# A change to a kernel

A Trainium2 kernel in raw Bass. Each change is traced through the code before it is run; then its result is given, and at the end why.

## The inputs

From the reference program:

~~~python
kernel_name = 'mk_conv_attn_hybrid_d2_conv_nhwc384_r4_0fae6f'
~~~

The reference program's inputs, by name, type and shape:

~~~text
x: float32 [8, 32, 32, 96]
L0_conv_qkv_w: float32 [96, 288]
L0_conv_qkv_b: float32 [288]
L0_conv_proj_w: float32 [96, 96]
L0_conv_proj_b: float32 [96]
L0_conv_rel_pos_h: float32 [63, 16]
L0_conv_rel_pos_w: float32 [63, 16]
L1_attn_w_attn: float32 [96, 288]
L1_attn_w_proj: float32 [96, 96]
L1_ffn_gate_w: float32 [96, 4]
L1_ffn_gate_b: float32 [4]
L1_ffn_w1: float32 [4, 96, 384]
L1_ffn_b1: float32 [4, 384]
L1_ffn_w2: float32 [4, 384, 96]
L1_ffn_b2: float32 [4, 96]
~~~

## The kernel

This version passes the check below. Parts that the changes do not touch are left out, as marked.

~~~python
from contextlib import ExitStack
import concourse.bass as bass
from concourse import mybir
F32 = mybir.dt.float32
F32R = mybir.dt.float32r
BF16 = mybir.dt.bfloat16
ALU = mybir.AluOpType
ACT = mybir.ActivationFunctionType
AX = mybir.AxisListType.X
B, HS, WS, C = 8, 32, 32, 96
T = HS * WS
NH, HD = 6, 16
P = 128
NT = T // P
HALF = 512
NC = T // HALF
PAIRS = NH // 2
NE, HID = 4, 384
HJ = HID // P
GROUP = C // 32
SCALE = HD ** -0.5
BIG = 1.0e30
WIN = 2 * HS - 1
GN_EPS, LN_EPS, GATE_EPS = 1e-5, 1e-5, 1e-9
REL_STEP = 4
REL_FILLS = HS // REL_STEP
ATT_FILLS = NH * NT
Q_SLOTS = (0, 0, 1, 1, 0, 2)
K_SLOTS = (0, 1, 0, 1, 2, 0)
C_ID, C_GRP, C_TIE, C_S1, C_S2, C_END = 0, 128, 224, 240, 241, 242
STAGES = ("p_gn", "p_qkv0", "gn", "attn1", "p_rel", "lead", "turn", "attn0", "qkv0", "attn0b", "norm", "mix")
LEAD = 8
QKV_AT = 2 * NT + 2
def max_cols(layer, t, kc):
    return max(0, min(HALF, (t + 1) * P - kc * HALF)) if layer else HALF
def max_steps(layer, heads):
    return [(h, t, kc) for h in heads for t in range(NT) for kc in range(NC) if max_cols(layer, t, kc)]
MAX_STEPS = {"attn0": max_steps(0, range(2, NH)), "attn1": max_steps(1, range(2, NH)), "lead": max_steps(0, range(2))}
PER_PAIR = [len(MAX_STEPS[s]) // (PAIRS - 1) for s in ("attn0", "attn1")]
LEAD_EARLY = 8
MAXES = [("max", i) for i in range(2 * NT)]
MIX = ([("val0", 0), ("val0", 1)] + [("rel", g) for g in range(6)]
       + [("ln", 0), ("gate", 0), ("up", 0), ("up", 1), ("den", 0), ("down", 0), ("up", 2), ("rel", 6), ("down", 1), ("res", 0),
          ("up", 3), ("down", 2), ("rel", 7), ("up", 4), ("down", 3), ("nrm", 0), ("back", 0), ("up", 5), ("down", 4),
          ("up", 6), ("tr", 0), ("down", 5), ("up", 7), ("qk", 0), ("qk", 1), ("down", 6), ("val", 0), ("lev", 0), ("val", 1),
          ("back", 1), ("up", 8), ("down", 7), ("up", 9), ("down", 8), ("up", 10), ("back", 2), ("down", 9)]
       + MAXES[:2] + [("up", 11)] + MAXES[2:4] + [("down", 10)] + MAXES[4:6] + [("down", 11)] + MAXES[6:8] + [("back", 3)]
       + MAXES[8:])
def there(stage, kind):
    if stage in ("p_gn", "p_qkv0", "p_rel"):
        return kind == "first"
    if stage in ("gn", "qkv0", "rel"):
        return kind in ("first", "second", "body")
    if stage in ("attn1", "turn", "norm", "a"):
        return kind != "first"
    return kind != "last"
def parts(kind):
    return [p for p in ("rel", "a", "next_mix") if there(p, kind)]
def part_of(what):
    return "a" if what[0] in ("up", "down", "back", "gate") else "rel" if what[0] in ("rel", "val0") else "next_mix"
def steps(stage, kind):
    return [x for x in MIX if part_of(x) in parts(kind)]
def fills(stage, kind):
    return [x for x in steps(stage, kind) if x[0] in ("up", "rel", "max", "res", "tr", "qk", "val", "val0")]
def by_act(what):
    return what[0] in ("up", "tr", "val", "val0")
_ATT = {"attn0": 1, "attn1": 1}
_PROJ = {"norm": 1, "next_mix": 1}
_DEN = {"turn": 1, "next_mix": 1}
_GN = {"p_gn": 1, "gn": 1}
_QKV0 = {"p_qkv0": 1, "qkv0": 1}
_LEVELS = {"p_qkv0": 2, "qkv0": 2, "next_mix": 2}
_NORMS = {**_GN, **_PROJ}
INCS = {
    "xt_in": {"gn": 16}, "x0_in": {"attn0": 16}, "out_done": {"a": 16},
    "gstat": _GN, "xnt_gn": _GN,
    "var_ready": _NORMS, "ln_var": _NORMS, "rs0": _NORMS,
    "t_full": {"p_qkv0": 4, "attn1": ATT_FILLS, "p_rel": REL_FILLS, "attn0": QKV_AT, "qkv0": 2,
               "attn0b": ATT_FILLS - QKV_AT, "rel": REL_FILLS + 2, "a": NE * HJ, "next_mix": 6 + 2 * NT},
    "s_full": {**{s: len(m) for s, m in MAX_STEPS.items()}, "norm": 4, "a": 2 * NE},
    "m_full": {"attn1": PAIRS, "lead": 1, "attn0": PAIRS - 1, "a": 1},
    "gsum_full": _GN, "gsum_free": _GN,
    "y_full": {"a": NE},
    "o_free": {s: PAIRS for s in _ATT},
    "lvl1": _LEVELS, "lvl2": _LEVELS, "lvl3": {"p_qkv0": 2, "qkv0": 2, "next_mix": 1},
    "lvl3_k1": {"next_mix": 1}, "wide3": {"p_qkv0": 2, "qkv0": 2},
    "spill_q": {"p_qkv0": 32, "qkv0": 32, "next_mix": 16}, "spill_k": {"p_qkv0": 32, "qkv0": 32, "next_mix": 16},
    "qr_in": {"p_qkv0": 96, "qkv0": 96}, "ab_in": {"p_qkv0": 384, "qkv0": 384},
    "l1_in": {"next_mix": 192}, "l1_first": {"next_mix": 192},
    "rel_lead": {"p_rel": 2 * REL_FILLS, "rel": 2 * REL_FILLS},
    "rowmax": {"attn1": PAIRS - 1, "lead": 1, "attn0": PAIRS - 1},
    "negmax_in": {"attn1": 16 * PAIRS, "lead": 16, "attn0": 16 * (PAIRS - 1)},
    "p_used": {s: ATT_FILLS for s in _ATT},
    "h_used": {"a": NE * (HJ - 1)},
    "au_in": {s: 128 * PAIRS for s in _ATT},
    "lnl": _DEN, "il0": _DEN, "att_ready": _DEN, "xn_tok_ready": _PROJ,
    "gate_max_ready": {"a": 1}, "gate_exp_ready": {"a": 1},
    "pool_chain": {"turn": 4},
    "dve_chain": {"p_gn": 8, "gn": 8, "norm": 8, "a": 12, "next_mix": 10},
}
for _r in "tsmy":
    INCS[f"{_r}_free"] = dict(INCS[f"{_r}_full"])
INCS["ta_free"] = {"p_qkv0": 2, "rel": 2, "a": NE * HJ, "next_mix": 3}
INCS["r_free"] = {"qkv0": 2}
INCS["t_free"] |= {"p_qkv0": 2, "qkv0": 0, "rel": REL_FILLS, "a": 0, "next_mix": 3 + 2 * NT}
START = 2
def kind_of(it):
    if it is None:
        return "first"
    return "body" if not isinstance(it, int) else {0: "second", B - 2: "pre"}.get(it, "last")
def incs(sem, stage, kind):
    table = INCS[sem]
    if stage == "mix":
        return sum(table.get(p, 0) for p in parts(kind))
    return table.get(stage, 0) if there(stage, kind) else 0
def before(sem, stage, kind):
    return sum(incs(sem, s, kind) for s in STAGES[:STAGES.index(stage)])
def total(sem, kind):
    return before(sem, "mix", kind) + incs(sem, "mix", kind)
PER = {s: total(s, "body") for s in INCS}
def upto(sem, it, stage, n):
    kind = kind_of(it)
    here = START + before(sem, stage, kind) + n
    if it is None:
        return here
    here += total(sem, "first")
    if kind == "second":
        return here
    if kind == "last":
        return here + total(sem, "second") + (B - 3) * PER[sem] + total(sem, "pre")
    return it * PER[sem] + (total(sem, "second") - PER[sem] + here)
def att_t(layer, n):
    return ("attn0b", n - QKV_AT) if layer == 0 and n >= QKV_AT else (f"attn{layer}", n)
def att_m(layer, p):
    return ("attn1", p) if layer else ("attn0", p - 1) if p else ("lead", 0)
def next_layer0(it):
    return kind_of(it) in ("first", "second", "body")
def next_lead(it):
    return kind_of(it) != "last"
def t_slot(stage, n):
    return n % 2
def s_bank(stage, n):
    return n % 2
def q_from(layer, kt):
    return kt * P if layer else 0
def build(nc, x_tok, x_t, consts, hots, masks, w_qkv0, b_qkv0, w_p0, b_p0, rel_h, rel_w, w_qkv1, w_p1, gate_w, gate_b,
          w1, b1, w2, b2, out):
    with ExitStack() as ctx:
        def sb(name, shape, dt=F32):
            return ctx.enter_context(nc.sbuf_tensor(name, shape, dt))
        def ps(name, shape):
            return ctx.enter_context(nc.psum_tensor(name, shape, F32))
        sems = {n: ctx.enter_context(nc.semaphore(n)) for n in INCS}
# ... lines 154 to 193 left out
        t_free, r_free = sems["t_free"], sems["r_free"]
        s_free = sems["s_free"]
        m_free = sems["m_free"]
        y_free = sems["y_free"]
        const_in = ctx.enter_context(nc.semaphore("const_in"))
        setup = ctx.enter_context(nc.semaphore("setup"))
        first_x = ctx.enter_context(nc.semaphore("first_x"))
# ... lines 201 to 260 left out
        scr = nc.dram_tensor("scr", [C, 2, 3, T], BF16).ap()
        scr32 = nc.dram_tensor("scr32", [C, 4, T], F32).ap()
        scr_d = scr.rearrange("(h d) s l t -> d s l h t", d=HD)
        scr1 = nc.dram_tensor("scr1", [C, 2, 3, T], BF16).ap()
# ... lines 265 to 283 left out
            def fill_slots(dst, src_d, s, slots, heads, done):
                for n, l in enumerate(slots):
                    sp.dma_start(dst[n * HD:(n + 1) * HD, heads, :], src_d[:, s, l, heads]).then_inc(done, 16)
            def gather(it, layer, p):
                sp.wait_ge(o_free, upto("o_free", it, f"attn{layer}", p + 1))
                for hh in range(2):
                    for c in range(NC):
                        h, j = 2 * p + hh, 32 * (2 * hh + c)
                        rows, cols = slice(h * HD, (h + 1) * HD), slice(c * HALF, (c + 1) * HALF)
                        sp.dma_start(au[rows, cols], ot[j:j + HD, p, :]).then_inc(au_in, 16)
                        sp.dma_start(lb[rows, cols], ot[j + HD:j + 2 * HD, p, :]).then_inc(au_in, 16)
            def spill_levels(it, st):
                sp.wait_ge(lvl3, upto("lvl3", it, st, 1))
                sp.dma_start(scr[:, 0], split[:, 0]).then_inc(spill_q, 16)
                sp.wait_ge(lvl3, upto("lvl3", it, st, 2))
                sp.dma_start(scr[:, 1], split[:, 1]).then_inc(spill_k, 16)
                sp.wait_ge(spill_q, upto("spill_q", it, st, 16))
                fill_slots(qr, scr_d, 0, Q_SLOTS, slice(0, NH), qr_in)
            def spill_wide(it, st):
                sp.wait_ge(wide3, upto("wide3", it, st, 1))
                sp.dma_start(scr32[:, 0:2], qb_raw[0:C, 0:2, :]).then_inc(spill_q, 16)
                sp.wait_ge(wide3, upto("wide3", it, st, 2))
                sp.dma_start(scr32[:, 2:4], qb_raw[0:C, 2:4, :]).then_inc(spill_k, 16)
                sp.wait_ge(spill_q, upto("spill_q", it, st, 32))
                sp.wait_ge(spill_k, upto("spill_k", it, st, 32))
            def operands0(heads):
                fill_slots(qa, scr_d, 0, Q_SLOTS[:4], heads, ab_in)
                fill_slots(ka, scr_d, 1, K_SLOTS[:4], heads, ab_in)
                for n in range(2):
                    rows = slice(64 + n * HD, 64 + (n + 1) * HD)
                    sp.dma_start(qb_raw[rows, heads, :], scr32_d[:, n, heads]).then_inc(ab_in, 16)
                    sp.dma_start(kb_raw[rows, heads, :], scr32_d[:, 3 - n, heads]).then_inc(ab_in, 16)
            def slots1(it):
                sp.wait_ge(lvl3, upto("lvl3", it, "mix", 1))
                sp.dma_start(scr1[:, 0], split[:, 0]).then_inc(spill_q, 16)
                sp.wait_ge(lvl3_k1, upto("lvl3_k1", it, "mix", 1))
                sp.dma_start(scr1[:, 1], split[:, 1]).then_inc(spill_k, 16)
                sp.wait_ge(spill_q, upto("spill_q", it, "mix", 16))
                fill_slots(qr, scr1_d, 0, Q_SLOTS, slice(0, 2), l1_first)
                sp.wait_ge(spill_k, upto("spill_k", it, "mix", 16))
                fill_slots(kr, scr1_d, 1, K_SLOTS, slice(0, 2), l1_first)
                fill_slots(qr, scr1_d, 0, Q_SLOTS, slice(2, NH), l1_in)
                fill_slots(kr, scr1_d, 1, K_SLOTS, slice(2, NH), l1_in)
            def load_x(row):
                sp.dma_start(xg[0:C, :], x_t[row]).then_inc(xt_in, 16)
            def attention1(it):
                if next_layer0(it):
                    load_x(it + 2)
                for p in range(PAIRS):
                    gather(it, 1, p)
# ... lines 334 to 347 left out
            def store(it, row):
                sp.wait_ge(y_free, upto("y_free", it, "mix", NE))
                sp.dma_start(out[row], x2[:, :, :]).then_inc(out_done, 16)
# ... lines 351 to 374 left out
        def _(pe):
            mm = nc.tensor.matmul
            def take_t(it, stage, n):
                pe.wait_ge(t_free, upto("t_free", it, stage, n - 1))
                return psT[:, t_slot(stage, n), :]
            def take_mixed(it, stage, what):
                all_fills = fills(stage, kind_of(it))
                n = all_fills.index(what)
                until = all_fills[:n - 1] if n >= 2 else []
                act = len([x for x in until if by_act(x)])
                if until and by_act(until[-1]):
                    pe.wait_ge(ta_free, upto("ta_free", it, stage, act))
                else:
                    pe.wait_ge(t_free, upto("t_free", it, stage, len(until) - act))
                return psT[:, t_slot(stage, n), :]
            def qk(layer, o, s):
                k, w, x = C + 1 - layer, wqkv[layer], (xg, xnt)[layer]
                for c in range(NC):
                    last = mm(o[0:C, c * HALF:(c + 1) * HALF], w[0:k, s * C:(s + 1) * C],
                              x[0:k, c * HALF:(c + 1) * HALF], start=True, stop=True)
                last.then_inc(t_full, 1)
            def val(layer, o, half):
                k, w, x = C + 1 - layer, wqkv[layer], (xg, xnt)[layer]
                for i in range(4):
                    t = 4 * half + i
                    last = mm(o[:, i * C:(i + 1) * C], x[0:k, t * P:(t + 1) * P], w[0:k, 2 * C:3 * C],
                              start=True, stop=True)
                last.then_inc(t_full, 1)
            def bias(o, g):
                q_cols = qr[0:C, :, :].rearrange("c h (a b) -> c h a b", b=WS)
                for i in range(REL_STEP):
                    r = REL_STEP * g + i
                    window = slice(HS - 1 - r, 2 * HS - 1 - r)
                    mm(o[0:HS, 256 * i:256 * i + NH * WS], relt[:, 0, window], qr[0:C, :, r * WS:(r + 1) * WS],
                       start=True, stop=True)
                    last = mm(o[HS:2 * HS, 256 * i:256 * i + NH * HS], relt[:, 1, window], q_cols[:, :, :, r],
                              start=True, stop=True)
                last.then_inc(t_full, 1)
            def max_scores(it, st, fill):
                h, t, kc = MAX_STEPS[st][fill]
                layer = 1 if st == "attn1" else 0
                n = max_cols(layer, t, kc)
                pe.wait_ge(s_free, upto("s_free", it, st, fill - 1))
                bank = psS[:, s_bank(st, fill), :]
                q, k, rows = ((qa, ka, P), (qr, kr, C))[layer]
# ... lines 420 to 425 left out
            def transpose_max(it, layer, p):
                ms, n = att_m(layer, p)
                if layer == 1 and p == 0:
                    pe.wait_ge(t_free, upto("t_free", it, ms, 0))
                else:
                    pe.wait_ge(rowmax, upto("rowmax", it, ms, p if layer else n + 1))
                pe.wait_ge(m_free, upto("m_free", it, ms, n))
                mm(psM[0:2 * NT, 0:P], mrow[:, p % 2, :], ident, is_transpose=True, start=True,
                   stop=True).then_inc(m_full, 1)
# ... lines 435 to 459 left out
                    if kt == 0:
                        pe.wait_ge(o_free, upto("o_free", it, st, p))
                    for hh in range(2):
                        ts, n = att_t(layer, (p * NT + kt) * 2 + hh)
                        pe.wait_ge(t_free, upto("t_free", it, ts, n + 1))
                        for c in range(NC):
                            a, j = max(q0, c * HALF), 32 * (2 * hh + c)
                            if a >= (c + 1) * HALF:
                                continue
                            end = NT if layer == 0 else (c + 1) * HALF // P
                            last = mm(psO[j:j + 2 * HD, a - c * HALF:HALF], v[:, kt, 2 * p + hh, :],
                                      probs[:, (2 * kt + hh) % 4, a:(c + 1) * HALF], start=kt == 0, stop=kt == end - 1)
                        last.then_inc(p_used, 1)
                n = PER_PAIR[layer]
                lead = layer == 1 and next_lead(it)
                if layer == 1:
                    pe.wait_ge(y_free, upto("y_free", it, st, 0))
                    transpose_max(it, 1, 0)
                    pe.wait_ge(l1_in, upto("l1_in", it, "attn1", 0))
                    for fill in range(LEAD):
                        max_scores(it, st, fill)
                for p in range(PAIRS):
                    next_q = layer == 0 and p == 1 and next_layer0(it)
                    skip = LEAD if layer == 1 and p == 0 else 0
                    ahead = [(st, f) for f in range(p * n + skip, (p + 1) * n)] if p + 1 < PAIRS else []
                    if lead and p:
                        early = range(LEAD_EARLY) if p == 1 else range(LEAD_EARLY, len(MAX_STEPS["lead"]))
                        ahead += [("lead", f) for f in early]
                    points, sent = [0], [0]
                    def between():
                        points[0] += 1
                        until = min(len(ahead), len(ahead) * points[0] // (5 * (NT - 2)))
                        for stage, fill in ahead[sent[0]:until]:
                            if stage == "lead" and fill == 0:
                                pe.wait_ge(ab_in, upto("ab_in", it, "lead", 0))
                            max_scores(it, stage, fill)
                        sent[0] = until
                    if layer == 0:
                        pe.wait_ge(negmax_in, upto("negmax_in", it, st, 16 * p))
                    else:
                        pe.wait_ge(negmax_in, upto("negmax_in", it, st, 16 * (p + 1)))
                    for kt in range(NT):
                        for hh in range(2):
                            scores(p, kt, hh, between)
                        if kt >= 1:
                            values(p, kt - 1)
                        between()
                        if kt == 0 and next_q:
                            next_qkv(it, "qkv0")
                        if kt == 0 and layer == 1 and p == 1 and next_layer0(it):
                            group_means(it, "gn")
                        if kt == NT - 2 and p + 1 < PAIRS:
                            transpose_max(it, layer, p + 1)
                        elif kt == NT - 2 and lead:
                            transpose_max(it, 0, 0)
                        if layer == 0 and p == PAIRS - 1 and it is not None:
                            if kt == 1:
                                res_norm(it)
                            elif kt == NT - 2:
                                tr_norm(it)
                    values(p, NT - 1)
            def res_norm(it):
                pe.wait_ge(att_ready, upto("att_ready", it, "turn", 1))
                for b in range(NC):
                    pe.wait_ge(s_free, upto("s_free", it, "norm", b - 1))
                    for i in range(4):
                        t = 4 * b + i
                        last = mm(psS[:, b, i * C:(i + 1) * C], att[0:C, t * P:(t + 1) * P], wp[1][:, :], start=True,
                                  stop=True)
                    last.then_inc(s_full, 1)
            def tr_norm(it):
                pe.wait_ge(xn_tok_ready, upto("xn_tok_ready", it, "norm", 1))
                for b in range(NC):
                    pe.wait_ge(s_free, upto("s_free", it, "norm", b + 1))
                    for i in range(4):
                        last = mm(psS[0:C, b, i * P:(i + 1) * P], xn_tok[:, 4 * b + i, :], ident, is_transpose=True,
                                  start=True, stop=True)
                    last.then_inc(s_full, 1)
            def res(it, stage, layer):
                k = C + 1 - layer
                pe.wait_ge(att_ready, upto("att_ready", it, stage, 1))
                o = take_mixed(it, stage, ("res", layer))
                for t in range(NT):
                    a = (t // 4) * HALF + (t % 4) * C
                    last = mm(o[:, a:a + C], att[0:k, t * P:(t + 1) * P], wp[layer][0:k, :], start=True, stop=True)
                last.then_inc(t_full, 1)
            def tr(it, stage, layer):
                pe.wait_ge(xn_tok_ready, upto("xn_tok_ready", it, stage, 1))
                o = take_mixed(it, stage, ("tr", layer))
                for t in range(NT):
                    last = mm(o[0:C, t * P:(t + 1) * P], xn_tok[:, t, :], ident, is_transpose=True, start=True,
                              stop=True)
                last.then_inc(t_full, 1)
            def gate_scores(it):
                pe.wait_ge(s_free, upto("s_free", it, "mix", 0))
                pe.wait_ge(m_free, upto("m_free", it, "mix", 0))
                for t in range(NT):
                    last = mm(psM[:, t * NE:(t + 1) * NE], xf[:, t * P:(t + 1) * P], gw[:, :], start=True, stop=True)
                last.then_inc(m_full, 1)
            def up(it, stage, n):
                o, (x, j) = take_mixed(it, stage, ("up", n)), divmod(n, HJ)
                a = x * HID + j * P
                for c in range(NC):
                    last = mm(o[:, c * HALF:(c + 1) * HALF], w1s[:, a:a + P], xf[:, c * HALF:(c + 1) * HALF],
                              start=True, stop=True)
                last.then_inc(t_full, 1)
            def down(it, stage, n):
                x, j = divmod(n, HJ)
                if j == 0:
                    pe.wait_ge(s_free, upto("s_free", it, stage, 2 * x))
                fs = fills(stage, kind_of(it))
                written = len([f for f in fs[:fs.index(("up", n)) + 1] if by_act(f)])
                pe.wait_ge(ta_free, upto("ta_free", it, stage, written))
                for c in range(NC):
                    last = mm(psS[0:C, c, :], w2s[:, n, :], hbuf[:, n % 4, c * HALF:(c + 1) * HALF], start=j == 0,
                              stop=j == HJ - 1)
                    if j == HJ - 1:
                        last.then_inc(s_full, 1)
                    elif c == NC - 1:
                        last.then_inc(h_used, 1)
            def back(it, stage, x):
                i = x
                pe.wait_ge(s_free, upto("s_free", it, stage, 2 * i + 2))
                pe.wait_ge(y_free, upto("y_free", it, stage, i))
                if i == 0:
                    pe.wait_ge(m_free, upto("m_free", it, stage, 1))
                    pe.wait_ge(o_free, upto("o_free", it, stage, 0))
                for t in range(NT):
                    last = mm(psOM[:, t // 4, (t % 4) * C:(t % 4 + 1) * C], yt[:, t * P:(t + 1) * P],
                              ident[0:C, 0:C], is_transpose=True, start=True, stop=True)
                last.then_inc(y_full, 1)
            def first_maxima(it, stage, i):
                o, (h, t) = take_mixed(it, stage, ("max", i)), divmod(i, NT)
                q, k, rows, layer = qr, kr, C, 1
                for c in range(NC):
                    n = max_cols(layer, t, c)
                    if not n:
                        continue
                    diagonal = layer == 1 and n < HALF or (t + 1) * P == (c + 1) * HALF and layer == 1
                    last = mm(o[:, c * HALF:c * HALF + n], q[0:rows, h, t * P:(t + 1) * P],
                              k[0:rows, h, c * HALF:c * HALF + n], start=True, stop=not diagonal)
                    if diagonal:
                        last = mm(o[:, c * HALF + n - P:c * HALF + n], ident_b[:, :], mask_q[:, :], start=False,
                                  stop=True)
                last.then_inc(t_full, 1)
            def mix(it):
                for what, n in steps("mix", kind_of(it)):
                    if what == "gate":
                        gate_scores(it)
                    elif what == "val0":
                        val(0, take_mixed(it, "mix", (what, n)), n)
                    elif what == "rel":
                        if n == 0:
                            pe.wait_ge(qr_in, upto("qr_in", it, "mix", 0))
                        bias(take_mixed(it, "mix", (what, n)), n)
                    elif what == "up":
                        up(it, "mix", n)
                    elif what == "down":
                        down(it, "mix", n)
                    elif what == "back":
                        back(it, "mix", n)
                    elif what == "res":
                        res(it, "mix", n)
                    elif what == "tr":
                        tr(it, "mix", n)
                    elif what == "qk":
                        if n == 0:
                            fs = fills("mix", kind_of(it))
                            written = len([f for f in fs[:fs.index(("tr", 0)) + 1] if by_act(f)])
                            pe.wait_ge(ta_free, upto("ta_free", it, "mix", written))
                        qk(1, take_mixed(it, "mix", ("qk", n)), n)
                    elif what == "val":
                        val(1, take_mixed(it, "mix", ("val", n)), n)
                    elif what == "max":
                        if n == 0:
                            pe.wait_ge(l1_first, upto("l1_first", it, "mix", 192))
                        first_maxima(it, "mix", n)
            def group_means(it, st):
                pe.wait_ge(gstat, upto("gstat", it, st, 1))
                mm(psM[0:C, 256:258], group, gst[:, :], start=True, stop=True).then_inc(gsum_full, 1)
            def next_qkv(it, st):
                pe.wait_ge(xnt_gn, upto("xnt_gn", it, "gn" if st == "qkv0" else "p_gn", 1))
                for s in range(2):
                    qk(0, take_t(it, st, s), s)
                if st == "p_qkv0":
                    for b in range(2):
                        val(0, take_t(it, st, 2 + b), b)
                    pe.wait_ge(ta_free, upto("ta_free", it, st, 2))
            def prologue():
                group_means(None, "p_gn")
                next_qkv(None, "p_qkv0")
                pe.wait_ge(qr_in, upto("qr_in", None, "p_rel", 0))
                for g in range(REL_FILLS):
                    bias(take_t(None, "p_rel", g), g)
                group_means(None, "gn")
                pe.wait_ge(ab_in, upto("ab_in", None, "lead", 0))
                pe.wait_ge(t_free, upto("t_free", None, "lead", 0))
                for fill in range(len(MAX_STEPS["lead"])):
                    max_scores(None, "lead", fill)
                transpose_max(None, 0, 0)
            pe.wait_ge(const_in, 16 * len(loads))
# ... lines 661 to 678 left out
        def rel_views(dst, base, g, o):
            o = o.rearrange("p (i r) -> p i r", r=256)[:, :, 0:NH * HS]
            r = slice(REL_STEP * g, REL_STEP * (g + 1))
            return ((dst[base:base + HS].rearrange("p h (a b) -> p a h b", b=WS)[:, r],
                     o[0:HS].rearrange("p i (h b) -> p i h b", h=NH)),
                    (dst[base + HS:base + 2 * HS].rearrange("p h (a b) -> p h a b", b=WS)[:, :, :, r],
                     o[HS:2 * HS].rearrange("p i (h a) -> p h a i", h=NH)))
        @block.scalar
        def _(act):
            A = nc.scalar.activation
            def rstd_guess(it, stage, v, lnv, y):
                act.wait_ge(var_ready, upto("var_ready", it, stage, 1))
                A(lnv, v, ACT.Ln).then_inc(ln_var, 1)
                act.wait_ge(ln_var, upto("ln_var", it, stage, 1))
                A(y, lnv, ACT.Exp, scale=-0.5).then_inc(rs0, 1)
            def exp_table():
                nc.scalar.preload_act_table_set("natural_log_exp_and_others")
            def levels_a(it, stage, layer, s):
                n = s if layer == 0 else fills(stage, kind_of(it)).index(("qk", s))
                if s == 0:
                    act.wait_ge(spill_q, upto("spill_q", it, stage, 0))
                    act.wait_ge(spill_k, upto("spill_k", it, stage, 0))
                act.wait_ge(t_full, upto("t_full", it, stage, n + 1))
                A(split[:, s, 0, :], psT[0:C, t_slot(stage, n), :], ACT.Copy, scale=(1.0, SCALE)[s]).then_inc(lvl1, 1)
            def keep_values(it, stage, layer, b):
                n = 2 + b if stage == "p_qkv0" else fills(stage, kind_of(it)).index(("val" if layer else "val0", b))
                act.wait_ge(t_full, upto("t_full", it, stage, n + 1))
                A(vs[layer][:, 4 * b:4 * b + 4, :, 0:HD],
                  psT[:, t_slot(stage, n), 0:4 * C].rearrange("p (t h d) -> p t h d", t=4, h=NH),
                  ACT.Copy).then_inc(ta_free, 1)
            def levels_b(it, stage, layer, s):
                if stage == "qkv0":
                    act.wait_ge(r_free, upto("r_free", it, stage, s + 1))
                else:
                    freed = s + 1
                    if layer == 1:
                        fs = fills(stage, kind_of(it))
                        freed = len([f for f in fs[:fs.index(("qk", s)) + 1] if not by_act(f)])
                    act.wait_ge(t_free, upto("t_free", it, stage, freed))
                A(split[:, s, 1, :], res_of[s][0:C, :], ACT.Copy).then_inc(lvl2, 1)
            def levels_c(it, stage, s):
                act.wait_ge(lvl1, upto("lvl1", it, stage, s + 1))
                A(wide[:, 2 * s, :], split[:, s, 0, :], ACT.Copy)
                act.wait_ge(lvl3, upto("lvl3", it, stage, s + 1))
                A(wide[:, 2 * s + 1, :], split[:, s, 2, :], ACT.Copy).then_inc(wide3, 1)
            def neg_max(it, layer, p):
                ms, n = att_m(layer, p)
                act.wait_ge(m_full, upto("m_full", it, ms, n + 1))
                act.wait_ge(negmax_in, upto("negmax_in", it, ms, 16 * max(p - 1, 0) if layer else 0))
                A(negm[layer][:, p % 2, :], psM[0:2 * NT, 0:P], ACT.Copy, scale=-1.0).then_inc(m_free, 1)
                act.wait_ge(m_free, upto("m_free", it, ms, n + 1))
                row = (qb_raw, qr)[layer][C:C + 1, 2 * p:2 * p + 2, :]
                act.dma_start(row.rearrange("o h (t q) -> o (h t) q", q=P),
                              negm_raw[layer][:, p % 2, :]).then_inc(negmax_in, 16)
            def attention(it, layer):
                st = f"attn{layer}"
                def evacuate(p):
                    if layer == 0 and p == 0 and it is not None:
                        act.wait_ge(att_ready, upto("att_ready", it, "attn0", 0))
                    act.wait_ge(p_used, upto("p_used", it, st, 2 * NT * (p + 1)))
                    act.wait_ge(au_in, upto("au_in", it, st, 0))
                    A(ot[:, p, :], psO, ACT.Copy).then_inc(o_free, 1)
                if layer == 1:
                    neg_max(it, 1, 0)
                    exp_table()
                for p in range(PAIRS):
                    next_q = layer == 0 and next_layer0(it)
                    for kt in range(NT):
                        for hh in range(2):
                            n = (p * NT + kt) * 2 + hh
                            ts, m = att_t(layer, n)
                            act.wait_ge(t_full, upto("t_full", it, ts, m + 1))
                            act.wait_ge(p_used, upto("p_used", it, st, max(n - 3, 0)))
                            q0 = q_from(layer, kt)
                            A(probs[:, n % 4, q0:T], psT[:, t_slot(ts, m), q0:T], ACT.Exp).then_inc(t_free, 1)
                        if kt == 0 and p >= 1:
                            evacuate(p - 1)
                        if next_q and p == 1 and kt == 0:
                            for s in range(2):
                                levels_a(it, "qkv0", 0, s)
                        if kt == NT - 2 and p + 1 < PAIRS:
                            neg_max(it, layer, p + 1)
                        elif kt == NT - 2 and layer == 1 and next_lead(it):
                            neg_max(it, 0, 0)
                        if kt == 2 and p == 1 and layer == 1 and next_layer0(it):
                            rstd_guess(it, "gn", gm[:, 3:4], gm[:, 4:5], gm[:, 5:6])
                        if kt == 2 and p == 0 and layer == 0 and it is not None:
                            den(it, "turn")
                        if layer == 0 and p == PAIRS - 1 and it is not None and kt == 2:
                            rstd_guess(it, "norm", sm[:, 5, :], sm[:, 6, :], sm[:, 7, :])
                        if next_q and p == 1 and kt in (1, 2):
                            levels_b(it, "qkv0", 0, kt - 1)
                        if next_q and p == 1 and kt == 4:
                            levels_c(it, "qkv0", 0)
                        if next_q and p == 2 and kt == 1:
                            levels_c(it, "qkv0", 1)
                evacuate(PAIRS - 1)
            def den(it, stage):
                act.wait_ge(au_in, upto("au_in", it, stage, 0))
                act.wait_ge(lvl3, upto("lvl3", it, stage, 0))
                A(il[:, :], lb[:, :], ACT.Ln).then_inc(lnl, 1)
                act.wait_ge(lnl, upto("lnl", it, stage, 1))
                A(il[:, :], il[:, :], ACT.Exp, scale=-1.0).then_inc(il0, 1)
            def rel(it, stage, g, fill):
                if g == 0:
                    act.wait_ge(spill_q, upto("spill_q", it, stage, 0))
                    act.wait_ge(spill_k, upto("spill_k", it, stage, 0))
                act.wait_ge(t_full, upto("t_full", it, stage, fill + 1))
                rows, cols = rel_views(qa, 64, g, psT[:, t_slot(stage, fill), :])
                A(rows[0], rows[1], ACT.Copy).then_inc(rel_lead, 1)
                A(cols[0], cols[1], ACT.Copy).then_inc(rel_lead, 1)
            def tr(it, stage, layer):
                n = fills(stage, kind_of(it)).index(("tr", layer))
                act.wait_ge(t_full, upto("t_full", it, stage, n + 1))
                A(xnt[0:C, :], psT[0:C, t_slot(stage, n), :], ACT.Copy).then_inc(ta_free, 1)
            def gelu(it, stage, n):
                fill = fills(stage, kind_of(it)).index(("up", n))
                used = n - 4
                done = used // HJ
                if done >= 0 and used % HJ == HJ - 1:
                    act.wait_ge(s_full, upto("s_full", it, stage, 2 * (done + 1)))
                elif done >= 0:
                    act.wait_ge(h_used, upto("h_used", it, stage, (HJ - 1) * done + used % HJ + 1))
                act.wait_ge(t_full, upto("t_full", it, stage, fill + 1))
                A(hbuf[:, n % 4, :], psT[:, t_slot(stage, fill), :], ACT.Gelu).then_inc(ta_free, 1)
            def expert_out(it, stage, x):
                i = x
                act.wait_ge(y_full, upto("y_full", it, stage, i))
                for c in range(NC):
                    act.wait_ge(s_full, upto("s_full", it, stage, 2 * i + c + 1))
                    A(yt[:, c * HALF:(c + 1) * HALF], psS[0:C, c, :], ACT.Identity,
                      bias=b2s[:, x:x + 1]).then_inc(s_free, 1)
            def mix(it):
                for what, n in steps("mix", kind_of(it)):
                    if what == "gate":
                        act.wait_ge(gate_max_ready, upto("gate_max_ready", it, "mix", 1))
                        A(g4[:, 1], g4[:, 0], ACT.Exp).then_inc(gate_exp_ready, 1)
                    elif what == "val0":
                        keep_values(it, "mix", 0, n)
                    elif what == "rel":
                        rel(it, "mix", n, fills("mix", kind_of(it)).index((what, n)))
                    elif what == "up":
                        gelu(it, "mix", n)
                    elif what == "down" and n % HJ == HJ - 1:
                        expert_out(it, "mix", n // HJ)
                    elif what == "ln":
                        den(it, "mix")
                    elif what == "nrm":
                        exp_table()
                        rstd_guess(it, "mix", sm[:, 5, :], sm[:, 6, :], sm[:, 7, :])
                    elif what == "tr":
                        tr(it, "mix", n)
                    elif what == "qk":
                        levels_a(it, "mix", 1, n)
                    elif what == "val":
                        keep_values(it, "mix", 1, n)
                    elif what == "lev":
                        for s in range(2):
                            levels_b(it, "mix", 1, s)
            act.wait_ge(const_in, 16 * len(loads))
            act.wait_ge(setup, n_setup)
            exp_table()
            rstd_guess(None, "p_gn", gm[:, 3:4], gm[:, 4:5], gm[:, 5:6])
            for s in range(2):
                levels_a(None, "p_qkv0", 0, s)
            for b in range(2):
                keep_values(None, "p_qkv0", 0, b)
            for s in range(2):
                levels_b(None, "p_qkv0", 0, s)
            for s in range(2):
                levels_c(None, "p_qkv0", s)
            for g in range(REL_FILLS):
                rel(None, "p_rel", g, g)
            rstd_guess(None, "gn", gm[:, 3:4], gm[:, 4:5], gm[:, 5:6])
            neg_max(None, 0, 0)
            attention(None, 0)
            mix(None)
            attention(0, 1)
            attention(0, 0)
            mix(0)
            with act.Fori(1, B - 2) as it:
                attention(it, 1)
                attention(it, 0)
                mix(it)
            attention(B - 2, 1)
            attention(B - 2, 0)
            mix(B - 2)
            attention(B - 1, 1)
            den(B - 1, "turn")
            rstd_guess(B - 1, "norm", sm[:, 5, :], sm[:, 6, :], sm[:, 7, :])
            mix(B - 1)
        @block.gpsimd
        def _(pool):
            def level3(it, stage):
                for s in range(1 if stage == "mix" else 2):
                    pool.wait_ge(lvl2, upto("lvl2", it, stage, s + 1))
                    nc.gpsimd.tensor_tensor(split[:, s, 2, :], res_of[s][0:C, :], split[:, s, 1, :],
                                            ALU.subtract).then_inc(lvl3, 1)
            def den(it):
                g = nc.gpsimd
                pool.wait_ge(il0, upto("il0", it, "turn", 1))
                g.tensor_tensor(lb[:, :], lb[:, :], il[:, :], ALU.mult).then_inc(pool_chain, 1)
                pool.wait_ge(pool_chain, upto("pool_chain", it, "turn", 1))
                g.tensor_tensor(lb[:, :], lb[:, :], il[:, :], ALU.mult).then_inc(pool_chain, 1)
                g.tensor_tensor(att[0:C, :], il[:, :], il[:, :], ALU.add).then_inc(pool_chain, 1)
                pool.wait_ge(pool_chain, upto("pool_chain", it, "turn", 3))
                g.tensor_tensor(il[:, :], att[0:C, :], lb[:, :], ALU.subtract).then_inc(pool_chain, 1)
                pool.wait_ge(pool_chain, upto("pool_chain", it, "turn", 4))
                g.tensor_tensor(att[0:C, :], il[:, :], au[:, :], ALU.mult).then_inc(att_ready, 1)
            level3(None, "p_qkv0")
            level3(None, "qkv0")
            level3(None, "mix")
            den(0)
            level3(0, "qkv0")
            level3(0, "mix")
            with pool.Fori(1, B - 2) as it:
                den(it)
                level3(it, "qkv0")
                level3(it, "mix")
            den(B - 2)
            level3(B - 2, "mix")
            den(B - 1)
        @block.vector
        def _(dve):
            V = nc.vector
            done = [0]
            def ready(ins):
                done[0] += 1
                ins.then_inc(setup, 1)
                dve.wait_ge(setup, done[0])
            dve.wait_ge(const_in, 16 * len(loads))
            hot = resid[0:2 * HS, :]
            ready(V.tensor_copy(ident_b[:, :], ident))
            ready(V.tensor_copy(mask_q[:, :], probs[:, 0, 0:P]))
            ready(V.tensor_copy(mask_k[:, :], probs[:, 0, P:2 * P]))
            for h in range(NH):
                ready(V.tensor_copy(ka[64:128, h, :], hot))
                ready(V.tensor_copy(kb[0:64, h, :], hot))
            for ones in (kr[C:C + 1, :, :], kb[C:C + 1, :, :].bitcast(F32), xnt[C:C + 1, :],
                         xg[C:C + 1, :], xf[C:C + 1, :], att[C:C + 1, :],
                         vs[0][:, :, :, HD:2 * HD], vs[1][:, :, :, HD:2 * HD]):
                ready(V.memset(ones, 1.0))
            ready(V.memset(mx[0][:, :, :, :], -BIG))
            ready(V.memset(mx[1][:, :, :, :], -BIG))
            ready(V.tensor_copy(rell[:, :, :], relf[:, :, :]))
            ready(V.scalar_tensor_tensor(out=relr[:, :, :], in0=rell[:, :, :], scalar=cst[0:C, C_S1:C_S1 + 1],
                                         in1=relf[:, :, :], op0=ALU.mult, op1=ALU.add))
# ... lines 926 to 932 left out
            def link(it, stage, ins):
                key = (kind_of(it), stage)
                count[key] = count.get(key, 0) + 1
                ins.then_inc(dve_chain, 1)
                dve.wait_ge(dve_chain, upto("dve_chain", it, stage, count[key]))
            def newton(it, stage, v, y, tmp, out):
                dve.wait_ge(rs0, upto("rs0", it, stage, 1))
                link(it, stage, V.tensor_tensor(tmp, y, y, ALU.mult))
                link(it, stage, V.tensor_tensor(tmp, tmp, v, ALU.mult))
                link(it, stage, V.tensor_scalar(tmp, tmp, -0.5, 1.5, ALU.mult, ALU.add))
                link(it, stage, V.tensor_tensor(out, y, tmp, ALU.mult))
# ... lines 944 to 959 left out
            def group_var(it, st):
                dve.wait_ge(gsum_full, upto("gsum_full", it, st, 1))
                V.tensor_scalar(gm[:, 0:2], psM[0:C, 256:258], 0.25, None, ALU.mult).then_inc(gsum_free, 1)
                dve.wait_ge(gsum_free, upto("gsum_free", it, st, 1))
                link(it, st, V.scalar_tensor_tensor(out=gm[:, 2:3], in0=gm[:, 0:1], scalar=gm[:, 0:1], in1=gm[:, 1:2],
                                                op0=ALU.mult, op1=ALU.subtract))
                V.tensor_scalar(gm[:, 3:4], gm[:, 2:3], -1.0, GN_EPS, ALU.mult, ALU.add).then_inc(var_ready, 1)
            def group_norm(it, st):
                newton(it, st, gm[:, 3:4], gm[:, 5:6], gm[:, 6:7], gm[:, 7:8])
                V.tensor_scalar(xg[0:C, :], xg[0:C, :], gm[:, 0:1], gm[:, 7:8], ALU.subtract,
                                ALU.mult).then_inc(xnt_gn, 1)
            def residual(it, stage, layer, s):
                n = s if layer == 0 else fills(stage, kind_of(it)).index(("qk", s))
                dve.wait_ge(lvl1, upto("lvl1", it, stage, s + 1))
                if layer == 0 and s == 1:
                    dve.wait_ge(att_ready, upto("att_ready", it, stage, 0))
                V.scalar_tensor_tensor(out=res_of[s][0:C, :], in0=psT[0:C, t_slot(stage, n), :],
                                       scalar=(1.0, SCALE)[s], in1=split[:, s, 0, :], op0=ALU.mult,
                                       op1=ALU.subtract).then_inc(r_free if stage == "qkv0" else t_free, 1)
            def maxima(it, st, fills):
                layer = 1 if st == "attn1" else 0
                for fill in fills:
# ... lines 982 to 984 left out
                    V.reduce_max(mx[layer][:, p % 2, (h % 2) * NT + t, kc:kc + 1],
                                 psS[:, s_bank(st, fill), 0:max_cols(layer, t, kc)], AX).then_inc(s_free, 1)
                    if (fill + 1) % PER_PAIR[layer] == 0:
                        dve.wait_ge(s_free, upto("s_free", it, st, fill + 1))
                        dve.wait_ge(m_full, upto("m_full", it, st, max(p - 1, 0)))
                        V.tensor_tensor(mrow[:, p % 2, :], mx[layer][:, p % 2, :, 0], mx[layer][:, p % 2, :, 1],
                                        ALU.max).then_inc(rowmax, 1)
            def den(it, st):
                dve.wait_ge(il0, upto("il0", it, st, 1))
                link(it, st, V.tensor_tensor(lb[:, :], lb[:, :], il[:, :], ALU.mult))
                link(it, st, V.scalar_tensor_tensor(out=il[:, :], in0=lb[:, :], scalar=2.0, in1=il[:, :],
                                                op0=ALU.subtract, op1=ALU.mult))
                V.scalar_tensor_tensor(out=att[0:C, :], in0=il[:, :], scalar=-1.0, in1=au[:, :], op0=ALU.mult,
                                       op1=ALU.mult).then_inc(att_ready, 1)
            def res(it, st, layer):
                old, new = ((x0, x1), (x1, x2))[layer]
                new_b, old_b = (x[:, :, :].rearrange("p (b t) c -> p b (t c)", b=NC) for x in (new, old))
                if layer == 0:
                    dve.wait_ge(x0_in, upto("x0_in", it, st, 0))
                    n = fills(st, kind_of(it)).index(("res", layer))
                    dve.wait_ge(t_full, upto("t_full", it, st, n + 1))
                    o = psT[:, t_slot(st, n), :].rearrange("p (b r) -> p b r", b=NC)[:, :, 0:4 * C]
# ... lines 1007 to 1009 left out
                else:
                    dve.wait_ge(out_done, upto("out_done", it, st, 0))
                    for b in range(NC):
                        dve.wait_ge(s_full, upto("s_full", it, st, b + 1))
                        V.tensor_tensor(new_b[:, b], psS[:, b, 0:4 * C], old_b[:, b], ALU.add).then_inc(s_free, 1)
                    dve.wait_ge(s_free, upto("s_free", it, st, 2))
                for t in range(NT):
                    ins = V.bn_stats(st6[:, t, :], new[:, t, :])
# ... lines 1018 to 1027 left out
                V.tensor_scalar(sm[:, 5, :], sm[:, 4, :], LN_EPS, None, ALU.add).then_inc(var_ready, 1)
            def nrm(it, st, layer):
                new = (x1, x2)[layer]
                newton(it, st, sm[:, 5, :], sm[:, 7, :], sm[:, 9, :], sm[:, 10, :])
                for t in range(NT):
                    ins = V.tensor_scalar(xn_tok[:, t, :], new[:, t, :], sm[:, 8, t:t + 1], sm[:, 10, t:t + 1],
                                          ALU.subtract, ALU.mult)
                ins.then_inc(xn_tok_ready, 1)
# ... lines 1036 to 1039 left out
                def over(row):
                    return row.unsqueeze(2).to_broadcast([P, NT, NE])
# ... lines 1042 to 1062 left out
            def first_maxima(it, st, n):
                fill = fills(st, kind_of(it)).index(("max", n))
                cols = (n % NT + 1) * P
                if n == 0:
                    dve.wait_ge(m_full, upto("m_full", it, st, 0))
                dve.wait_ge(t_full, upto("t_full", it, st, fill + 1))
                V.reduce_max(mrow[:, 0, n:n + 1], psT[:, t_slot(st, fill), 0:cols], AX).then_inc(t_free, 1)
            def expert_add(it, stage, x):
                i = x
                dve.wait_ge(y_full, upto("y_full", it, stage, i + 1))
                dve.wait_ge(y_free, upto("y_free", it, stage, i))
                for t in range(NT):
                    y = psOM[:, t // 4, (t % 4) * C:(t % 4 + 1) * C]
                    ins = V.scalar_tensor_tensor(out=x2[:, t, :], in0=y, scalar=g4[:, 0, t, x:x + 1],
                                                 in1=x2[:, t, :], op0=ALU.mult, op1=ALU.add)
                ins.then_inc(y_free, 1)
            def norm(it):
                res(it, "norm", 1)
                nrm(it, "norm", 1)
                for b in range(NC):
                    dve.wait_ge(s_full, upto("s_full", it, "norm", 2 + b + 1))
                    V.tensor_copy(xf[0:C, b * HALF:(b + 1) * HALF], psS[0:C, b, :]).then_inc(s_free, 1)
            def rel(it, stage, g, fill):
                o = psT[:, t_slot(stage, fill), :]
                views = zip(rel_views(qa, 64, g, o), rel_views(qb, 0, g, o))
                for i, (lead, rest) in enumerate(views):
                    dve.wait_ge(rel_lead, upto("rel_lead", it, stage, 2 * g + i + 1))
                    ins = V.tensor_tensor(rest[0], rest[1], lead[0], ALU.subtract)
                ins.then_inc(t_free, 1)
            def mix(it):
                st = "mix"
                for what, n in steps(st, kind_of(it)):
                    if what == "gate":
                        gates(it)
                        dve.wait_ge(m_free, upto("m_free", it, st, 1))
                    elif what == "rel":
                        rel(it, st, n, fills(st, kind_of(it)).index((what, n)))
                    elif what == "back":
                        expert_add(it, st, n)
                    elif what == "den":
                        den(it, st)
                    elif what == "res":
                        res(it, st, n)
                    elif what == "nrm":
                        nrm(it, st, n)
                    elif what == "qk":
                        residual(it, st, 1, n)
                    elif what == "lev":
                        dve.wait_ge(lvl2, upto("lvl2", it, st, 2))
                        V.tensor_tensor(split[:, 1, 2, :], res_of[1][0:C, :], split[:, 1, 1, :],
# ... lines 1113 to 1129 left out
            def attention0(it):
                per = PER_PAIR[0]
                if next_layer0(it):
                    ahead = per + per * 5 // (5 * (NT - 2))
                    maxima(it, "attn0", range(ahead))
                    for s in range(2):
                        residual(it, "qkv0", 0, s)
                    maxima(it, "attn0", range(ahead, 2 * per))
                else:
                    maxima(it, "attn0", range(2 * per))
# ... lines 1140 to 1144 left out
            for g in range(REL_FILLS):
                rel(None, "p_rel", g, g)
            group_stats(None, "gn")
            group_var(None, "gn")
# ... lines 1149 to 1182 left out
def _hots(np):
    key = np.arange(T)
    return np.concatenate([key[None, :] // WS == np.arange(HS)[:, None],
                           key[None, :] % WS == np.arange(WS)[:, None]]).astype(np.float32)
def _masks(np):
    i, j = np.arange(P)[:, None], np.arange(P)[None, :]
    return np.concatenate([np.where(j > i, -BIG, 0), np.where(i > j, -BIG, 0)], 1).astype(np.float32)
def kernel(x, L0_conv_qkv_w, L0_conv_qkv_b, L0_conv_proj_w, L0_conv_proj_b, L0_conv_rel_pos_h, L0_conv_rel_pos_w,
# ... lines 1191 to 1194 left out
    def table(r):
        return np.tile(np.asarray(r)[::-1].T, (len(K_SLOTS), 1))
# ... lines 1197 to 1211 left out
    args = [nc.dram_tensor(n, a.shape, mybir.dt.from_np(a.dtype), kind="ExternalInput").ap()
            for n, a in arrays.items()]
    out = nc.dram_tensor("out", (B, P, NT, C), F32, kind="ExternalOutput").ap()
# ... lines 1215 to 1219 left out
~~~

## The check

Each version is built for the chip and then run in the instruction-level simulator with its race detector on. The run must end, and the outputs must be finite and agree with the reference within bounds. A version can fail by a data race, a semaphore race, a deadlock, NaN or inf, wrong values, a read of memory that it has not written, or a refusal by the build. The simulator fills memory that was never written with NaN and refuses most reads of bytes that still belong to an earlier tile.

## Change 1, to the kernel above

~~~diff
--- before.py
+++ after.py
@@ -39,13 +39,13 @@
 PER_PAIR = [len(MAX_STEPS[s]) // (PAIRS - 1) for s in ("attn0", "attn1")]
 LEAD_EARLY = 8
 MAXES = [("max", i) for i in range(2 * NT)]
-MIX = ([("val0", 0), ("val0", 1)] + [("rel", g) for g in range(6)]
-       + [("ln", 0), ("gate", 0), ("up", 0), ("up", 1), ("den", 0), ("down", 0), ("up", 2), ("rel", 6), ("down", 1), ("res", 0),
-          ("up", 3), ("down", 2), ("rel", 7), ("up", 4), ("down", 3), ("nrm", 0), ("back", 0), ("up", 5), ("down", 4),
-          ("up", 6), ("tr", 0), ("down", 5), ("up", 7), ("qk", 0), ("qk", 1), ("down", 6), ("val", 0), ("lev", 0), ("val", 1),
-          ("back", 1), ("up", 8), ("down", 7), ("up", 9), ("down", 8), ("up", 10), ("back", 2), ("down", 9)]
-       + MAXES[:2] + [("up", 11)] + MAXES[2:4] + [("down", 10)] + MAXES[4:6] + [("down", 11)] + MAXES[6:8] + [("back", 3)]
-       + MAXES[8:])
+MIX = ([("val0", 0), ("val0", 1), ("rel", 0), ("up", 0), ("rel", 1), ("up", 1), ("rel", 2), ("down", 0), ("rel", 3), ("ln", 0),
+        ("up", 2), ("rel", 4), ("down", 1), ("den", 0), ("rel", 5), ("up", 3), ("res", 0), ("down", 2), ("rel", 6), ("up", 4),
+        ("nrm", 0), ("down", 3), ("rel", 7), ("tr", 0), ("up", 5), ("qk", 0), ("qk", 1), ("val", 0), ("lev", 0), ("val", 1),
+        ("up", 6), ("down", 4), ("up", 7), ("gate", 0), ("down", 5), ("up", 8), ("down", 6), ("back", 0), ("down", 7), ("up", 9),
+        ("back", 1)]
+       + MAXES[:2] + [("down", 8)] + MAXES[2:4] + [("up", 10)] + MAXES[4:6] + [("down", 9), ("back", 2)] + MAXES[6:8]
+       + [("up", 11)] + MAXES[8:10] + [("down", 10)] + MAXES[10:12] + [("down", 11), ("back", 3)] + MAXES[12:])
 def there(stage, kind):
     if stage in ("p_gn", "p_qkv0", "p_rel"):
         return kind == "first"
@@ -557,6 +557,8 @@
                     last = mm(psM[:, t * NE:(t + 1) * NE], xf[:, t * P:(t + 1) * P], gw[:, :], start=True, stop=True)
                 last.then_inc(m_full, 1)
             def up(it, stage, n):
+                if n == 0:
+                    pe.wait_ge(s_free, upto("s_free", it, stage, 0))
                 o, (x, j) = take_mixed(it, stage, ("up", n)), divmod(n, HJ)
                 a = x * HID + j * P
                 for c in range(NC):
@@ -822,6 +824,7 @@
                     elif what == "down" and n % HJ == HJ - 1:
                         expert_out(it, "mix", n // HJ)
                     elif what == "ln":
+                        exp_table()
                         den(it, "mix")
                     elif what == "nrm":
                         exp_table()
~~~

### Trace

1. Hunks in order.
 - `MIX`: the step order shared by PE, ACT and DVE (SP and Pool wait on its semaphores). It moves `val0`, `rel`, `up`, `down`, `gate`, `ln`, `den`, `res`, `nrm`, `tr`, `qk`, `val`, `lev`, `back` and `max`. Touched: psT slots, psS, psM, psOM, `hbuf`, `yt`, and `t_free`, `ta_free`, `s_full`, `s_free`, `y_full`, `y_free`, `h_used`, `m_free`.
 - `up`: for n == 0, an added PE wait on `s_free` at 0 increments of mix.
 - ACT `ln`: an added `exp_table()` before `den`.

2. Constants: `HID` = 384 and P = 128 give HJ = 3. NE*HJ = 12 ups and 12 downs. Expert x owns downs 3x, 3x+1, 3x+2. `expert_out` on ACT runs at `n % HJ == HJ - 1`, so at downs 2, 5, 8, 11. The new list has each up, down, rel and back once. The max entries are 2+2+2+2+2+6 slices (`:2`, `2:4`, `4:6`, `6:8`, `8:10`, `10:12`, `12:`), all 16. The totals in `INCS` therefore still hold.

3. Does `up` 0 read `xf` before it is written, now that it precedes `gate`? `norm` writes `xf` with two copies, each `.then_inc(s_free, 1)`. `upto("s_free", it, "mix", 0)` counts all earlier stages' increments, including the 4 of `norm`. The new wait in `up` covers this before the matmul. `gate_scores` repeats it later, harmlessly. Closed by the added line.

4. Does the psT rotation survive mixed fills? `take_mixed` looks at `all_fills[:n - 1]`, whose last entry is fill n-2, the previous user of slot n % 2. It waits for that fill's own reader: `ta_free` if `by_act`, otherwise `t_free`. Trip `rel 0` (n = 2): until = [val0 0], so ta_free count 1. Trip `up 0` (n = 3): until = [val0 0, val0 1], so ta_free 2. Trip `rel 1` (n = 4): until ends with rel 0, so t_free 1. Each reader engine walks the same list, so the counts match. Closed.

5. Does `hbuf` (4 slots) get overwritten early, or does gelu wait on a later down? gelu n waits for down n-4. up 4 needs down 0 (earlier). up 5 needs down 1 (earlier). up 6 has used = 2, so it waits for `s_full` 2 from down 2 (earlier). up 7 needs down 3, up 8 needs down 4, up 9 has used = 5 and needs `s_full` 4 from down 5. up 10 needs down 6 and up 11 needs down 7. All precede in PE order. On `hbuf` alone nothing is circular.

6. Is the added table load harmful? `den` uses Ln and Exp, and the Gelu calls now come before it. The Trainium skill page on activation LUTs says `natural_log_exp_and_others` holds both exp and ln, so the preload names a fitting set. It touches no operand buffer. Closed.

7. First pass through mix, it = None: `there("a", "first")` is false, so no up, down, back or gate. The kept order is val0 0/1, rel 0-3, ln, rel 4, den, rel 5, res, rel 6, nrm, rel 7, tr, qk, val, lev, val, max. `qr` is last read by `bias` 7, ahead of qk. SP refills `qr` only after `lvl3`, which follows `lvl2`, and `levels_b` waits for a `t_free` count that includes DVE's rel 7. Closed.

8. First pass with part "a", it = 0. Can psS and `yt` advance between experts? Increments are relative to the start of mix.
 - PE down 0-2 fill psS for expert 0 and `s_full` goes to 2. ACT at down 2: `y_full` 0 is met, it writes `yt`, and `s_free` = 2.
 - PE down 3 (x = 1, j = 0) waits `s_free` 2: met.
 - PE down 4, up 7, gate, down 5: `s_full` = 4.
 - ACT at down 5 runs `expert_out(it, "mix", 1)`: `act.wait_ge(y_full, upto("y_full", it, stage, i))` with i = 1. It needs one `y_full` increment of this mix, which comes only from `back` 0.
 - PE after down 5 runs up 8, down 6, then back 0.
 - down 6 has divmod(6, 3) = (2, 0), so `pe.wait_ge(s_free, upto("s_free", it, stage, 2 * x))` needs 4. Only `expert_out` 0 and 1 supply them, two each.

9. Might another increment meet either wait? `INCS["s_free"]` for part "a" copies `s_full`: 2*NE = 8, exactly two for each `expert_out`. `next_mix` and `rel` have none, and `res` with layer 0 uses psT. `y_full` has `{"a": NE}`, one per `back`. START = 2 is added on both sides: `upto(..., n+1)` on a full semaphore means n+1 real increments. No slack appears. The setup of initial values is left out, but `max_scores` waiting `fill - 1` for its two banks fits START exactly.

10. Can up 8 hold PE earlier, or ACT overtake? up 8's fill n-2 is up 6, since up 7 lies between; its gelu precedes down 5 on ACT. PE passes up 8 and stops at down 6. ACT is stopped in `expert_out` 1 and executes in order. The ring is: PE down 6 ← `s_free` 4 ← ACT `expert_out` 1 ← `y_full` 1 ← PE back 0, behind down 6 in PE's program. The old order had back 0 before down 4, so `y_full` was already 1 when ACT reached down 5.

11. Remaining backs: back 1 comes after down 7 and up 9, ahead of down 8, so `expert_out` 2 at down 8 finds `y_full` 2. back 2 comes after down 9 (x = 3), which needs `s_free` 6 from `expert_out` 2, which needs `y_full` 2 from back 1: no ring. Only back 0 is misplaced.

12. gates, part of `res` and other setup lines are left out, so aliasing among scratch buffers cannot be checked. The printed lines show no race before the stop. The cycle of step 10 depends on no timing and is met in mix of it = 0 on every schedule. The forecast is a hang there.

Verdict before the run: it deadlocks (chance of passing: 2 in 100).

### Result

The version deadlocked.

~~~text
DeadlockException: Deadlock detected!
simulate(): machine quiescent with 6 timeline(s) still parked — deadlock:
  Core 0: PE waits for ACT, ACT waits for PE.
  The program has branches, so an instruction said to be still to come may never run.
  Core 0: PE is stuck at I-2819 (EventSemaphore, just before kernel.py:576): s_free (Sem141) is 248 and must be >= 250. ACT I-7612 (Activation, kernel.py:811) would add 1, but comes 1 instruction after I-7611, where ACT is stuck; 377 more instructions would add to it.
  Core 0: ACT is stuck at I-7611 (EventSemaphore, just before kernel.py:811): y_full (Sem113) is 2 and must be >= 3. PE I-2833 (Matmult, kernel.py:590) would add 1, but comes 12 instructions after I-2819, where PE is stuck; 15 more instructions would add to it.
  Core 0: DVE is stuck at I-10384 (EventSemaphore, just before kernel.py:1079): y_full (Sem113) is 2 and must be >= 3. PE I-2833 (Matmult, kernel.py:590) would add 1, but comes 12 instructions after I-2819, where PE is stuck; 15 more instructions would add to it.
  Core 0: PL is stuck at I-9357 (TensorTensor, kernel.py:883): il0 (Sem133) is 5 and must be >= 6. ACT I-8076 (Activation, kernel.py:783) would add 1, but comes 214 instructions after I-7611, where ACT is stuck; 4 more instructions would add to it.
  Core 0: SP is stuck at I-389 (DMACopy, kernel.py:350): y_free (Sem143) is 2 and must be >= 6. DVE I-10392 (TensorScalarPtr, kernel.py:1079) would add 1, but comes 8 instructions after I-10384, where DVE is stuck; 15 more instructions would add to it.
~~~

## Trying a fix

Step 10 already found this ring. PE is parked before line 576, in `down` 6, with `s_free` 248 of 250; ACT is parked before line 811, in `expert_out` 1, with `y_full` 2 of 3. The awaited Matmult is `back` 0, so it has to precede `down` 6 in `MIX`.

~~~diff
--- before.py
+++ after.py
@@ -43,5 +43,5 @@
         ("up", 2), ("rel", 4), ("down", 1), ("den", 0), ("rel", 5), ("up", 3), ("res", 0), ("down", 2), ("rel", 6), ("up", 4),
         ("nrm", 0), ("down", 3), ("rel", 7), ("tr", 0), ("up", 5), ("qk", 0), ("qk", 1), ("val", 0), ("lev", 0), ("val", 1),
-        ("up", 6), ("down", 4), ("up", 7), ("gate", 0), ("down", 5), ("up", 8), ("down", 6), ("back", 0), ("down", 7), ("up", 9),
+        ("up", 6), ("down", 4), ("up", 7), ("gate", 0), ("down", 5), ("up", 8), ("back", 0), ("down", 6), ("down", 7), ("up", 9),
         ("back", 1)]
        + MAXES[:2] + [("down", 8)] + MAXES[2:4] + [("up", 10)] + MAXES[4:6] + [("down", 9), ("back", 2)] + MAXES[6:8]
~~~

`back` 0 needs `s_free` 2 from `expert_out` 0 and `m_free` 1 after `gate`; both are reachable before ACT's wait in `expert_out` 1. It then supplies `y_full`, and ACT supplies the `s_free` 4 that `down` 6 needs. Backs 1 to 3 already stand ahead of their dependents, and no fill or count changes. The remaining risk is a race in the left-out `gates` or in buffer aliases, which the earlier hang could have hidden. Chance of passing: 80 in 100.

The patched version passed the check.

The run confirms that with ("back", 0) ahead of ("down", 6) all iterations finish with no race and agreeing values; the version was not run on a chip. This cures the fault by swapping two neighbouring entries of the shared `MIX`, which changes the order on PE alone, and adds no wait. It gives up only the issue of `down` 6 before `back` 0. The rest of the reordering stays, but the added wait in `up` and the extra `exp_table()` were not tested alone.

## Why change 1 failed

The rule comes from the code: `back` x - 1 must be issued before PE waits on what `expert_out` x frees, or on anything ACT does after it, because `expert_out` drains psS only after `y_full` has counted that `back`. Before the change the list order alone protected this, with ("back", 0) ahead of ("down", 4). A chip would hang too: the waits are the program's own and no timing satisfies them.

The trace in hindsight. The trace's forecast of a hang was right. Step 8 decided it, and step 10 closed the ring with exactly the pair in the message. Step 2 is false where it says the max entries are "2+2+2+2+2+6 slices": they are six slices of 2 and one of 4, still 16. Step 1 is false where it lists `val0` among the moved steps: both `val0` entries stand first in the old and the new list. The result bears out step 9's reading of START: `y_full` at 2 with target 3 is the offset of 2 and no earlier increment. Step 11's claim that only `back` 0 is misplaced fits the patched version, which leaves the other three backs where the change put them. Step 12 rightly left scratch aliasing open, since those lines are not printed; the passing run showed no race there.

To carry over. When a shared step list is reordered, check for each expert x from 1 on that `back` x - 1 precedes, in PE's order, every PE wait on what ACT does in `expert_out` x or later. Such waits include that of the first `down` that needs the banks `expert_out` x frees, that of `back` x itself, and that of any `up`, `down` or `max` that needs a later gelu. Check also that `gate` precedes `back` 0.
